# A change to a kernel

A Trainium2 kernel in raw Bass. Each change is traced through the code before it is run; then its result is given, and at the end why.

## The inputs

From the reference program:

~~~python
kernel_name = 'mk_xattn_ffn_d4_seqx_r8_367e93'
~~~

The reference program's inputs, by name, type and shape:

~~~text
x: float32 [4, 512, 128]
ctx_1024: float32 [4, 77, 128]
mask_BxS2_bf1: bool [4, 77]
mask_Bx1xSxS2_fk1: float32 [4, 1, 512, 77]
mask_BxS2_bk0: bool [4, 77]
L0_xattn_Wq: float32 [128, 128]
L0_xattn_bq: float32 [128]
L0_xattn_Wk: float32 [128, 128]
L0_xattn_bk: float32 [128]
L0_xattn_Wv: float32 [128, 128]
L0_xattn_bv: float32 [128]
L0_xattn_Wo: float32 [128, 128]
L0_xattn_bo: float32 [128]
L0_ffn_Wg: float32 [128, 8]
L0_ffn_gamma: float32 [8, 128]
L0_ffn_beta: float32 [8, 128]
L0_ffn_W1: float32 [8, 128, 512]
L0_ffn_b1: float32 [8, 512]
L0_ffn_W2: float32 [8, 512, 128]
L0_ffn_b2: float32 [8, 128]
L1_xattn_ln_x_g: float32 [128]
L1_xattn_ln_x_b: float32 [128]
L1_xattn_ln_l_g: float32 [128]
L1_xattn_ln_l_b: float32 [128]
L1_xattn_qn_g: float32 [64]
L1_xattn_kn_g: float32 [64]
L1_xattn_Wq: float32 [128, 1024]
L1_xattn_Wkv: float32 [128, 2048]
L1_xattn_Wout: float32 [1024, 128]
L1_xattn_bout: float32 [128]
L1_ffn_router_w: float32 [8, 128]
L1_ffn_actor_w1: float32 [50, 128]
L1_ffn_actor_b1: float32 [50]
L1_ffn_actor_w2: float32 [6, 50]
L1_ffn_actor_b2: float32 [6]
L1_ffn_gate_w: float32 [8, 336, 128]
L1_ffn_up_w: float32 [8, 336, 128]
L1_ffn_down_w: float32 [8, 128, 336]
L2_xattn_wq: float32 [128, 128]
L2_xattn_bq: float32 [128]
L2_xattn_wk: float32 [128, 128]
L2_xattn_bk: float32 [128]
L2_xattn_wv: float32 [128, 128]
L2_xattn_bv: float32 [128]
L2_xattn_wo: float32 [128, 128]
L2_xattn_bo: float32 [128]
L2_ffn_P_w: float32 [64, 128]
L2_ffn_U1: float32 [12, 64]
L2_ffn_U2: float32 [12, 64]
L2_ffn_U3: float32 [12, 64]
L2_ffn_W1: float32 [12, 512, 128]
L2_ffn_W2: float32 [12, 128, 512]
L2_ffn_b2: float32 [12, 128]
L3_xattn_ln_gamma: float32 [128]
L3_xattn_ln_beta: float32 [128]
L3_xattn_Wq: float32 [128, 512]
L3_xattn_Wkv: float32 [128, 1024]
L3_xattn_Wout: float32 [512, 128]
L3_ffn_router_w: float32 [128, 8]
L3_ffn_router_b: float32 [8]
L3_ffn_sw1: float32 [128, 256]
L3_ffn_sb1: float32 [256]
L3_ffn_sw2: float32 [256, 128]
L3_ffn_sb2: float32 [128]
L3_ffn_rw1: float32 [8, 128, 256]
L3_ffn_rb1: float32 [8, 256]
L3_ffn_rw2: float32 [8, 256, 128]
L3_ffn_rb2: float32 [8, 128]
~~~

## The kernel

This version passes the check below. Parts that the changes do not touch are left out, as marked.

~~~python
import math
from collections import namedtuple
from contextlib import ExitStack
import concourse.bass as bass
from concourse import mybir
F32 = mybir.dt.float32
F32R = mybir.dt.float32r
U8 = mybir.dt.uint8
U32 = mybir.dt.uint32
ALU = mybir.AluOpType
ACT = mybir.ActivationFunctionType
AX = mybir.AxisListType
P = 128
BATCH, SEQ, KEYS = 4, 512, 77
TILES = BATCH * SEQ // P
TPB = SEQ // P
HALVES = 2
NORM_EPS = 1e-5
# ... lines 19 to 23 left out
ROWS = ["L0_bv", "L0_bo", "L1_bout", "L2_bv", "L2_bo", "L3f_rb", "L1f_b2"]
class Core:
    def __init__(self, nc, ctx, dram, layers):
        self.nc, self.ctx, self.dram, self.layers = nc, ctx, dram, layers
        self.ps = ctx.enter_context(nc.psum_tensor("banks", [P, 8, 512], F32))
        self.spread = {tag: nc.dram_tensor(f"spread_{tag}", (P, P), F32).ap() for tag in ("L0f", "L1f", "L3f")}
        self.resid = self.sb(ctx, "resid", [P, TILES, P])
        self.normT = self.sb(ctx, "normT", [P, TILES * P])
# ... lines 32 to 37 left out
        self.ident = self.sb(ctx, "ident", [P, P])
        self.vecs = self.sb(ctx, "vecs", [P, NVEC])
        self.rows = self.sb(ctx, "rows", [P, len(ROWS), P])
# ... lines 41 to 44 left out
        self.count12 = self.sb(ctx, "count12", [P, 12])
    def sb(self, ctx, name, shape, dt=F32):
        return ctx.enter_context(self.nc.sbuf_tensor(f"sb_{name}", shape, dt))
    def sem(self, name):
        return self.nc.alloc_semaphore(name)
# ... lines 50 to 55 left out
        at = VECS[name][0] + i
# ... lines 57 to 65 left out
    for _ in range(n):
        pe.matmul(c.ps[:, bank, 0:P], c.ident[:], c.ident[:], start=True, stop=True)
class InOrder:
    def __init__(self, eng, sem):
        self.eng, self.sem, self.n = eng, sem, 0
    def __call__(self, ins, base=0):
        self.n += 1
        ins.then_inc(self.sem, 1)
        self.eng.wait_ge(self.sem, base + self.n)
def bcast(ap, dims):
    for i, d in enumerate(dims):
        if d is not None:
# ... lines 78 to 84 stand in the diff
    early = c.ctx.enter_context(ExitStack())
    made = LatentContext(c, early)
    with nc.Block() as block:
        @block.sync
        def _(sp):
            sp.dma_start(c.resid[:], d["x"]).then_inc(x_in, 16)
            sp.dma_start(c.ctxT[:], d["ctxT"]).then_inc(loaded, 16)
            fetch.sync(sp)
            sp.dma_start(c.rows[:], d["rows"]).then_inc(loaded, 16)
            sp.wait_ge(loaded, 32)
        @block.gpsimd
        def _(pool):
# ... lines 97 to 103 left out
            pool.affine_select(out=c.ident[:], in_=c.ident[:], compare_op=ALU.not_equal, fill=1.0, base=0,
                               pattern=[[-1, P]], channel_multiplier=1)
            step(pool.affine_select(out=c.head16[:], in_=c.head16[:], compare_op=ALU.is_ge, fill=0.0, base=0,
                                    pattern=[[-8, 16]], channel_multiplier=1))
            step(pool.affine_select(out=c.head16[:], in_=c.head16[:], compare_op=ALU.is_ge, fill=0.0, base=7,
                                    pattern=[[8, 16]], channel_multiplier=-1))
            step(pool.memset(c.pairsum[0:64, 0:64], 1.0))
# ... lines 111 to 116 stand in the diff
            made.tensor(pe)
            norm.turn(pe, 0, 1)
            norm.turn(pe, 1, 2)
        @block.scalar
        def _(act):
            made.sync(act)
            act.dma_start(c.vecs[:], d["vecs"]).then_inc(vecs_in, 16)
            made.scalar(act, vecs_in)
            norm.roots(act, 0, 3)
            norm.take(act, 0, 1)
            norm.take(act, 1, 2)
# ... lines 128 to 137 left out
class Fetch:
    def __init__(self, c, tag, turn, tiles):
        self.tile, self.sem, self.loads, at = {}, {}, [], 0
        for name, shape, loads in tiles:
# ... lines 142 to 152 left out
    def sync(self, sp):
        for tile, loaded, source in self.loads:
            sp.dma_start(tile, source).then_inc(self.sem[loaded], 16)
# ... lines 156 to 163 stand in the diff
            "stats", "mean", "work", "square", "root", "inverse", "std2"))
        self.stage, self.normT, self.high, self.low = c.norm_stage, c.normT, c.norm_high, c.norm_low
        self.order, self.steps = c.sem(f"{tag}_norm_order"), 0
        self.var_ready, self.std_ready, self.staged, self.turned, self.ready, self.parted = (c.sem(f"{tag}_norm_{n}") for n in (
            "var_ready", "std_ready", "staged", "turned", "ready", "parted"))
        self.kinds = 1 if inner_eps is None else 2
    def step(self, dve, ins):
        self.steps += 1
        ins.then_inc(self.order, 1)
        dve.wait_ge(self.order, self.steps)
    def moments(self, dve, first, last):
        c, at = self.c, slice(first * TPB, last * TPB)
        for n in range(first * TPB, last * TPB):
            ins = dve.bn_stats(self.stats[:, n, :], c.resid[:, n, :])
        self.step(dve, ins)
        me, mo = self.stats[:, at, 1], self.stats[:, at, 4]
        half, gap, spread = (self.work[:, i, at] for i in range(3))
# ... lines 181 to 185 left out
        self.step(dve, dve.scalar_tensor_tensor(out=gap, in0=gap, scalar=0.25, in1=gap, op0=ALU.mult, op1=ALU.mult))
        self.step(dve, dve.tensor_tensor(spread, spread, gap, ALU.add))
        ins = dve.tensor_scalar(self.square[:, 0, at], spread, NORM_EPS, None, ALU.add)
        if self.inner_eps is not None:
            ins = dve.tensor_scalar(self.square[:, 1, at], spread, 1.0 + self.inner_eps, NORM_EPS * self.inner_eps, ALU.mult, ALU.add)
        ins.then_inc(self.var_ready, last - first)
    def roots(self, act, first, last):
        at = slice(first * TPB, last * TPB)
        act.wait_ge(self.var_ready, last)
        act.activation(self.root[:, 0:self.kinds, at], self.square[:, 0:self.kinds, at], ACT.Sqrt).then_inc(self.std_ready, last - first)
    def scales(self, dve, first, last):
        at = slice(first * TPB, last * TPB)
        dve.wait_ge(self.std_ready, last)
        self.step(dve, dve.reciprocal(self.inverse[:, 0:self.kinds, at], self.root[:, 0:self.kinds, at]))
# ... lines 200 to 216 stand in the diff
        out = self.normT[:, b * SEQ:(b + 1) * SEQ]
        if self.gain is None:
            ins = act.activation(out, self.c.ps[:, bank, :], ACT.Copy)
        else:
            ins = act.activation(out, self.c.ps[:, bank, :], ACT.Identity, bias=self.shift, scale=self.gain)
        ins.then_inc(self.ready, 1)
    def part(self, dve, b):
        self.wait(dve, b)
        at = slice(b * SEQ, (b + 1) * SEQ)
        self.step(dve, dve.tensor_copy(self.high[:, at], self.normT[:, at]))
        dve.tensor_tensor(self.low[:, at], self.normT[:, at], self.high[:, at], ALU.subtract).then_inc(self.parted, 1)
    def wait(self, eng, b=BATCH - 1):
        eng.wait_ge(self.ready, b + 1)
    def wait_parts(self, eng, b=BATCH - 1):
        eng.wait_ge(self.parted, b + 1)
# ... lines 232 to 238 stand in the diff
    GROUP = 4
    COLS = P // GROUP if FB == 1 else D
    GROUPS = H // GROUP
    PROBS = TPB
# ... lines 243 to 246 left out
    with ExitStack() as ctx:
# ... lines 248 to 265 left out
        prob, top = c.sb(ctx, f"{tag}_prob", [P, PROBS, H * KEYS]), c.sb(ctx, f"{tag}_top", [P, HALVES, H])
# ... lines 267 to 272 left out
        keep_in, order, prepared, bias_added = (c.sem(f"{tag}_{n}") for n in ("keep_in", "order", "prepared", "bias_added"))
        k_done, kT_ready, kdiag_ready, v_done, v_clear, v_ready = (c.sem(f"{tag}_{n}") for n in (
            "k_done", "kT_ready", "kdiag_ready", "v_done", "v_clear", "v_ready"))
        q_done, q_ready, scored, masked, shifted, exped = (c.sem(f"{tag}_{n}") for n in (
            "q_done", "q_ready", "scored", "masked", "shifted", "exped"))
# ... lines 278 to 282 left out
        if split:
            K_AT, V_AT, TURN = (0,), Y, 4
            BANKS = 4
# ... lines 286 to 294 left out
        with nc.Block() as block:
            @block.sync
            def _(sp):
# ... lines 298 to 303 stand in the diff
                    pool.memset(v_all[:], 0.0).then_inc(v_clear, 1)
                def low_keys(b):
                    member = c.head16[:].rearrange("p (a g) -> p g a", g=GROUP)
                    if b == 0:
                        pool.wait_ge(k_low_ready, 1)
                    pool.tensor_tensor(kdiag_low[:, b, 0].rearrange("p (g a) k -> p g a k", g=GROUP),
                                       bcast(kT_low[:, 0, b * KEYS:(b + 1) * KEYS], [GROUP, H // GROUP, None]),
                                       bcast(member, [None, None, KEYS]), ALU.mult).then_inc(kdiag_low_ready, 1)
                def low_queries(b):
                    pool.wait_ge(q_high_ready, b + 1)
                    pool.tensor_tensor(q_low[:, b % HALVES], qT[:, b % HALVES, 0, :], q_high[:, b % HALVES], ALU.subtract).then_inc(q_low_ready, 1)
                def add_bias(b):
                    at = slice(b * TPB, (b + HALVES) * TPB)
                    pool.tensor_tensor(c.resid[:, at], c.resid[:, at], bcast(c.row(f"{tag}_bo"), [HALVES * TPB, None]), ALU.add).then_inc(bias_added, 1)
# ... lines 318 to 322 left out
                def divide(n):
                    for x in range(2):
                        pool.wait_ge(summed, n * 2 + x + 1)
                        half = slice(x * HALF, (x + 1) * HALF)
                        grid = prob[:, n % PROBS, :].rearrange("p (h k) -> p h k", h=H)[:, half]
                        pool.tensor_tensor(grid, grid, bcast(rsum[:, n % PROBS, half], [None, KEYS]), ALU.mult).then_inc(normed, 1)
# ... lines 329 to 634 left out
    def __init__(self, c, ctx, tag, width, k, tiles=TILES):
        self.c, self.width, self.k, self.tiles = c, width, k, tiles
        self.top = c.sb(ctx, f"{tag}_top", [P, tiles, 8])
        self.place = c.sb(ctx, f"{tag}_place", [P, tiles, 8], U32)
        self.placef = c.sb(ctx, f"{tag}_placef", [P, tiles, 8])
        self.hit = c.sb(ctx, f"{tag}_hit", [P, tiles, width, k])
# ... lines 641 to 658 left out
    def mark(self, dve, step):
        step(dve.tensor_tensor(self.hit[:], bcast(self.c.count12[:, 0:self.width], [self.tiles, None, self.k]),
                               bcast(self.placef[:, :, 0:self.k], [None, self.width, None]), ALU.is_equal))
    def weigh(self, dve, step, weights):
        step(dve.tensor_tensor(self.hit[:], self.hit[:], bcast(weights, [None, self.width, None]), ALU.mult))
# ... lines 664 to 666 left out
    def __init__(self, c, ctx, tag, n, tiles=TILES):
        self.c, self.n = c, n
        self.lead = c.sb(ctx, f"{tag}_lead", [P, tiles])
        self.exps = c.sb(ctx, f"{tag}_exps", [P, tiles, n])
        self.shifted, self.exped = c.sem(f"{tag}_rows_shifted"), c.sem(f"{tag}_rows_exped")
    def vector(self, dve, step, rows, lead=None):
# ... lines 673 to 677 left out
    def shift(self, dve, rows, lead):
        dve.tensor_tensor(self.exps[:], rows, bcast(lead, [None, self.n]), ALU.subtract).then_inc(self.shifted, 1)
    def divide(self, dve, step):
        dve.wait_ge(self.exped, 1)
        step(dve.tensor_reduce(self.lead[:], self.exps[:], AX.X, ALU.add))
        step(dve.reciprocal(self.lead[:], self.lead[:]))
        step(dve.tensor_tensor(self.exps[:], self.exps[:], bcast(self.lead[:], [None, self.n]), ALU.mult))
    def scalar(self, act):
        act.wait_ge(self.shifted, 1)
        act.activation(self.exps[:], self.exps[:], ACT.Exp).then_inc(self.exped, 1)
class TopTwo:
    E, FIRST = 8, 0
    CHOOSE_AT, FINISH_AT = 0, 0
    def __init__(self, c, ctx, norm, fetch):
        self.c, self.norm, self.fetch = c, norm, fetch
        self.wg = fetch.tile["wg"]
        self.rows = c.sb(ctx, "L0f_rows", [P, TILES, self.E])
        self.weight = c.sb(ctx, "L0f_weight", [P, TILES, self.E])
        self.total = c.sb(ctx, "L0f_total", [P, TILES])
        self.own = c.sb(ctx, "L0f_own", [P, P])
        self.top = TopK(c, ctx, "L0f", self.E, 2)
        self.soft = Softmax(c, ctx, "L0f", 2)
        self.scored, self.order = c.sem("L0f_scored"), c.sem("L0f_route_order")
# ... lines 701 to 705 left out
    def scalar(self, act):
        self.soft.scalar(act)
    def rank(self, dve):
        c, norm = self.c, self.norm
        self.step = step = InOrder(dve, self.order)
# ... lines 711 to 715 left out
        step = self.step
        self.soft.vector(dve, step, self.top.top[:, :, 0:2], self.top.top[:, :, 0])
        self.top.spread(dve, step, self.soft.exps[:], self.weight[:])
    def finish(self, dve):
        norm, step = self.norm, self.step
        step(dve.tensor_reduce(self.total[:], self.weight[:], AX.X, ALU.add))
        step(dve.tensor_tensor(self.total[:], self.total[:], norm.inverse[:, 0, :], ALU.mult))
    def add_own(self, dve, n):
        c, norm = self.c, self.norm
# ... lines 725 to 727 left out
    E, FIRST = 8, 0
# ... lines 729 to 732 left out
        self.c, self.fetch = c, fetch
        self.wr, self.a1, self.a2 = (fetch.tile[n] for n in ("wr", "a1", "a2"))
        self.hid = c.sb(ctx, "L1f_hid", [self.HID, TILES * P])
        self.rows = c.sb(ctx, "L1f_rows", [P, TILES, self.E])
# ... lines 737 to 739 left out
        self.top = TopK(c, ctx, "L1f", self.E, self.E)
        self.pick = TopK(c, ctx, "L1f_pick", 8, 1)
        self.soft = Softmax(c, ctx, "L1f", self.E)
        self.scored, self.order = c.sem("L1f_scored"), c.sem("L1f_route_order")
        self.hid_done, self.hid_ready = c.sem("L1f_actor_done"), c.sem("L1f_actor_ready")
# ... lines 745 to 760 left out
    def scalar(self, act):
        self.soft.scalar(act)
        for b in range(BATCH):
            act.wait_ge(self.hid_done, b + 1)
            act.activation(self.hid[:, b * SEQ:(b + 1) * SEQ], self.c.ps[0:self.HID, self.BANKS[b], :], ACT.Gelu_apprx_tanh,
                           bias=self.c.vec("L1f_b1")[0:self.HID]).then_inc(self.hid_ready, 1)
    def rank(self, dve):
        c = self.c
        self.step = step = InOrder(dve, self.order)
# ... lines 770 to 775 left out
        c, step = self.c, self.step
# ... lines 777 to 782 left out
    def finish(self, dve):
        c, step = self.c, self.step
        step(dve.tensor_tensor(self.keep[:], bcast(c.count12[:, 0:self.E], [TILES, None]),
                               bcast(self.pick.placef[:, :, 0], [None, self.E]), ALU.is_le))
        step(dve.tensor_tensor(self.keep[:], self.keep[:], self.top.top[:], ALU.mult))
        self.top.spread(dve, step, self.keep[:], self.weight[:])
class TopProbs:
    E, FIRST = 9, 1
    CHOOSE_AT, FINISH_AT = 0, 0
    def __init__(self, c, ctx, norm, fetch):
        self.c, self.fetch = c, fetch
        self.wr = fetch.tile["wr"]
        self.rows = c.sb(ctx, "L3f_rows", [P, TILES, 8])
        self.weight = c.sb(ctx, "L3f_weight", [P, TILES, 8])
        self.top = TopK(c, ctx, "L3f", 8, 2)
        self.soft = Softmax(c, ctx, "L3f", 8)
        self.scored, self.order = c.sem("L3f_scored"), c.sem("L3f_route_order")
# ... lines 800 to 804 left out
    def scalar(self, act):
        self.soft.scalar(act)
    def rank(self, dve):
        c = self.c
        self.step = step = InOrder(dve, self.order)
# ... lines 810 to 817 left out
    def finish(self, dve):
        self.top.spread(dve, self.step, self.top.top[:, :, 0:2], self.weight[:])
def dense_experts(c, norm, fetch, nxt, tag, router_kind, kind, R, F, lag):
    nc, ps = c.nc, c.ps
# ... lines 822 to 824 left out
    W1, W2 = MM * F * R, F * P
    GAIN, SHIFT = W1 + F, W1 + F + 1
    func = {"relu": ACT.Relu, "gelu": ACT.Gelu, "swiglu": ACT.Silu}[kind]
    SLOTS, HBANKS, YBANKS, SIDE = lag + 1, 4 // MM, (4, 5, 6), 7
    FIRST_PART = 2 * SEQ
    with ExitStack() as ctx:
        route = router_kind(c, ctx, norm, fetch)
        E, FIRST, TURN_AT = route.E, route.FIRST, route.FINISH_AT + 1
        STEPS = E * BATCH
        w1, w2 = (fetch.tile[n] for n in ("w1", "w2"))
        b2 = None if gated else fetch.tile["b2"]
# ... lines 836 to 843 left out
        share, total = c.sb(ctx, f"{tag}_share", [P, HALVES, SEQ]), c.sb(ctx, f"{tag}_summed", [P, BATCH, SEQ])
        w_in, wide_in = [fetch.sem["first"], fetch.sem["second"]], c.pair(f"{tag}_wide_in")
        w1_parted, w2_parted, part_order, shift_done, shift_ready = (c.sem(f"{tag}_{n}") for n in (
            "w1_parted", "w2_parted", "part_order", "shift_done", "shift_ready"))
        hid_done, gate_ready, hid_read, high_ready, hid_ready, out_done, out_read, combined = (c.sem(f"{tag}_{n}") for n in (
            "hid_done", "gate_ready", "hid_read", "high_ready", "hid_ready", "out_done", "out_read", "combined"))
        routed, weight_turned, weight_ready, stored, wide_begun, back, added, weighed = (c.sem(f"{tag}_{n}") for n in (
            "routed", "weight_turned", "weight_ready", "stored", "wide_begun", "back", "added", "weighed"))
# ... lines 852 to 855 left out
        with nc.Block() as block:
# ... lines 857 to 1064 left out
            def _(dve):
# ... lines 1066 to 1124 left out
                def finish(b):
                    dve.wait_ge(back, b + 1)
                    x = c.resid[:, b * TPB:(b + 1) * TPB, :]
                    dve.tensor_tensor(x, ps[:, b, :].rearrange("p (t d) -> p t d", t=TPB), x, ALU.add).then_inc(added, 1)
# ... lines 1129 to 1141 left out
                for s in range(STEPS):
# ... lines 1143 to 1155 left out
                    if s == route.FINISH_AT:
                        route.finish(dve)
                        dve.engine_nop().then_inc(routed, 1)
# ... lines 1159 to 1162 left out
                    if s == STEPS - 2 and nxt is not None:
                        dve.wait_ge(added, 2)
                        nxt.norm.moments(dve, 0, 2)
                        nxt.norm.scales(dve, 0, 2)
# ... lines 1167 to 1172 stand in the diff
        self.c = c
        sb = lambda name, shape, dt=F32: c.sb(ctx, f"L1_{name}", shape, dt)
# ... lines 1175 to 1177 left out
        self.ones, self.all_one, self.top_wide = sb("ones", [P, P], F32R), sb("all_one", [P, 64]), sb("top_wide", [P, P])
        self.cx, self.stage = sb("cx", [KEYS, BATCH, P]), sb("cstage", [KEYS, BATCH, P])
        self.keep, self.keepT = sb("keep", [P, BATCH, KEYS], U8), sb("keepT", [KEYS, BATCH], U8)
        self.stats, self.work = sb("cstats", [KEYS, BATCH, 6]), sb("cwork", [KEYS, 6, BATCH])
        sem = lambda name: c.sem(f"L1_{name}")
        self.ctx_in, self.keep_in, self.order, self.prepared = sem("ctx_in"), sem("keep_in"), sem("corder"), sem("prepared")
        self.var_ready, self.std_ready, self.staged, self.turned, self.ready = (sem(n) for n in ("cvar_ready", "cstd_ready", "cstaged", "cturned", "ctx_ready"))
    def sync(self, sp):
        sp.dma_start(self.cx[:], self.c.dram["ctx"]).then_inc(self.ctx_in, 16)
        sp.dma_start(self.keep[:], self.c.dram["keep_L1"]).then_inc(self.keep_in, 16)
        sp.dma_start(self.keepT[:], self.c.dram["keep_L1T"]).then_inc(self.keep_in, 16)
    def gpsimd(self, pool):
        pool.memset(self.ones[:].bitcast(F32), 1.0)
        pool.memset(self.all_one[:], 1.0)
        pool.memset(self.top_wide[:], 0.0)
# ... lines 1193 to 1197 left out
    def scalar(self, act, vecs_in):
        act.wait_ge(self.var_ready, 1)
        act.activation(self.work[:, 4, :], self.work[:, 3, :], ACT.Sqrt).then_inc(self.std_ready, 1)
        act.wait_ge(vecs_in, 16)
        act.wait_ge(self.turned, 1)
        act.activation(self.cT[:], self.c.ps[:, 0, 0:BATCH * KEYS], ACT.Identity, bias=self.c.vec("L1_xb"), scale=self.c.vec("L1_xg")).then_inc(self.ready, 1)
    def vector(self, dve, vecs_in):
        step = InOrder(dve, self.order)
# ... lines 1206 to 1209 left out
        half, gap, spread, var, std, mean = (self.work[:, i, :] for i in range(6))
# ... lines 1211 to 1236 left out
def latent_attention(c, norm, fetch, nxt, made):
    nc, ps = c.nc, c.ps
    PAIRS, D, CTX = 8, 64, KEYS + 1
    CHUNKS = TPB + 1
# ... lines 1241 to 1245 left out
    for turn in range(TURNS + 1):
# ... lines 1247 to 1253 left out
    with ExitStack() as ctx:
# ... lines 1255 to 1268 left out
        probT, total = c.sb(ctx, "L1_probT", [P, CHUNKS, 2, SEQ]), c.sb(ctx, "L1_total", [P, 2, 2, SEQ])
        rsum, mixedT = fetch.tile["rsum"], c.sb(ctx, "L1_mixedT", [P, SEQ])
        w_in, out_in, w_parted, padded = (c.sem(f"L1_{n}") for n in ("w_in", "out_in", "w_parted", "padded"))
# ... lines 1272 to 1284 left out
        O, SIDE, ELSEWHERE = ps[:, 6, :], 7, {MT: None, KC: 4, NKC: 4, VC: 4, V4: 5, Y: 6, KL: 6}
# ... lines 1286 to 1308 left out
            def _(sp):
                weights = c.dram["L1_w"].rearrange("j p w f -> p j w f")
                sp.dma_start(w_more[:], weights[:, 1:, 0:2]).then_inc(w_in, 16)
                sp.dma_start(wo[:], c.dram["L1_wo"].rearrange("j p d -> p j d")).then_inc(out_in, 16)
                nxt.fetch.sync(sp)
# ... lines 1314 to 1363 left out
                def halves(out, ones_of, moving):
                    for h in range(2):
                        last = pe.matmul(out[HEAD[h]], ones_of(h), moving(h), start=True, stop=True)
                    return last
# ... lines 1368 to 1844 left out
def mixture_addressed(c, norm, fetch, nxt):
# ... lines 1846 to 1851 left out
    with ExitStack() as ctx:
# ... lines 1853 to 1878 left out
        SIDE = 6
# ... lines 1880 to 2132 left out
def program(nc, dram, out, layers=(0, 8)):
    with ExitStack() as ctx:
# ... lines 2135 to 2137 left out
        halves = lambda name, source: [(u, ("first", "second")[u], source(d[name][u])) for u in range(HALVES)]
        flat = lambda w: w.rearrange("r f d -> r (f d)")
        plain = lambda tag, blocks: [(f"w{n}", [P, blocks * P], [(None, "w", d[f"{tag}_w{n}"])]) for n in "kvq"] + [
# ... lines 2141 to 2148 stand in the diff
                     ("wr", [P, 8], [(None, "small", d["L1f_wr"])]), ("a1", [P, 50], [(None, "small", d["L1f_a1"])]), ("a2", [50, 6], [(None, "small", d["L1f_a2"])])]),
            ("L2", plain("L2", 1) + [("masks", [P, TILES, KEYS], [(None, "mask", d["L2_mask"])])]),
            ("L2f", [("pw", [P, 64], [(None, "small", d["L2f_pw"])]), ("u", [64, 36], [(None, "small", d["L2f_u"])]), ("b2", [12, P], [(None, "small", d["L2f_b2"])]),
                     ("w1", [P, HALVES, 4 * P], halves("L2f_w1", lambda w: w))]),
            ("L3", plain("L3", 4)),
# ... lines 2154 to 2162 stand in the diff
            Norm(c, "L2f", 5, split=True),
# ... lines 2164 to 2173 stand in the diff
            lambda *stage: mixture_addressed(c, *stage),
            lambda *stage: cross_attention(c, *stage, "L3", 8, 64, 64 ** -0.5, "barred"),
            lambda *stage: dense_experts(c, *stage, "L3f", TopProbs, "gelu", P, 2, 2),
# ... lines 2177 to 2186 left out
            def _(sp):
                sp.dma_start(out, c.resid[:]).then_inc(stored, 16)
                sp.wait_ge(stored, 16)
def laid_out(i):
# ... lines 2191 to 2202 left out
    rows = np.zeros((len(ROWS), P), np.float32)
    for n, k in enumerate(["L0_xattn_bv", "L0_xattn_bo", "L1_xattn_bout", "L2_xattn_bv", "L2_xattn_bo", "L3_ffn_router_b", "L1_ffn_actor_b2"]):
        rows[n, :a[k].size] = a[k]
    E = 8
    packed = lambda w, b, *more: np.concatenate([w, b.reshape(len(b), -1, P).transpose(0, 2, 1), *(m[:, :, None] for m in more)], 2)
    both = lambda n: np.concatenate([a[f"L3_ffn_s{n}"][None], a[f"L3_ffn_r{n}"]])
    ctx = a["ctx_1024"]
    got = {
# ... lines 2211 to 2215 left out
        **{f"L0_w{n}": a[f"L0_xattn_W{n}"].T for n in "qkv"}, "L0_wo": a["L0_xattn_Wo"].T[:, None],
        **{f"L2_w{n}": a[f"L2_xattn_w{n}"].T for n in "qkv"}, "L2_wo": a["L2_xattn_wo"].T[:, None],
# ... lines 2218 to 2225 stand in the diff
        "L1f_gu": np.stack([a["L1_ffn_gate_w"].transpose(0, 2, 1), a["L1_ffn_up_w"].transpose(0, 2, 1)], 2),
        "L1f_dn": a["L1_ffn_down_w"].transpose(0, 2, 1).reshape(E, 3, 112, P).transpose(0, 2, 1, 3),
# ... lines 2228 to 2236 left out
def kernel(**inputs):
# ... lines 2238 to 2241 left out
    dram = {k: nc.dram_tensor(k, v.shape, mybir.dt.from_np(v.dtype), kind="ExternalInput").ap() for k, v in arrays.items()}
# ... lines 2243 to 2246 left out
~~~

## The check

Each version is built for the chip and then run in the instruction-level simulator with its race detector on. The run must end, and the outputs must be finite and agree with the reference within bounds. A version can fail by a data race, a semaphore race, a deadlock, NaN or inf, wrong values, a read of memory that it has not written, or a refusal by the build. The simulator fills memory that was never written with NaN and refuses most reads of bytes that still belong to an earlier tile.

## Change 1, to the kernel above

~~~diff
--- before.py
+++ after.py
@@ -78,7 +78,7 @@
             ap = ap.unsqueeze(i + 1)
     shape = [ap.shape[0]] + [s if d is None else d for d, s in zip(dims, ap.shape[1:])]
     return ap.broadcast_to(shape)
-def constants(c, norm, fetch):
+def constants(c, norm, fetch, slots):
     nc, d = c.nc, c.dram
     loaded, x_in, built, vecs_in, ident_ready = c.sem("loaded"), c.sem("x_in"), c.sem("built"), c.sem("vecs_in"), c.sem("ident_ready")
     counts = c.ctx.enter_context(nc.sbuf_tensor("counts", [P, 12], mybir.dt.int32))
@@ -111,6 +111,7 @@
             step(pool.memset(c.pairsum[64:128, 64:128], 1.0))
             pool.engine_nop().then_inc(ident_ready, 1)
             made.gpsimd(pool)
+            slots.gpsimd(pool)
         @block.tensor
         def _(pe):
             pe.wait_ge(ident_ready, 1)
@@ -156,8 +157,8 @@
     def wait(self, eng, loaded):
         eng.wait_ge(self.sem[loaded], 16 * sum(load[1] == loaded for load in self.loads))
 class Norm:
-    def __init__(self, c, tag, turn, early=3, inner_eps=None, gain=None, shift=None, split=False):
-        self.early = early
+    def __init__(self, c, tag, turn, early=3, inner_eps=None, gain=None, shift=None, split=False, rows=None):
+        self.early, self.rows = early, rows
         self.c, self.split, self.inner_eps, self.gain, self.shift = c, split, inner_eps, gain, shift
         small = c.norm_small[turn % 2]
         self.stats, self.mean, self.work, self.square, self.root, self.inverse, self.std2 = (small[n] for n in (
@@ -200,17 +201,19 @@
         if self.inner_eps is not None:
             self.step(dve, dve.tensor_tensor(self.std2[:, at], self.root[:, 1, at], self.inverse[:, 0, at], ALU.mult))
     def normalise(self, dve, b):
-        if b >= HALVES:
+        if b >= HALVES and self.rows is None:
             dve.wait_ge(self.turned, b - HALVES + 1)
         for t in range(TPB):
             n = b * TPB + t
-            ins = dve.tensor_scalar(self.stage[:, b % HALVES, t, :], self.c.resid[:, n, :], self.mean[:, n:n + 1],
+            ins = dve.tensor_scalar(self.staged_tile(b, t), self.c.resid[:, n, :], self.mean[:, n:n + 1],
                                     self.inverse[:, self.kinds - 1, n:n + 1], ALU.subtract, ALU.mult)
         ins.then_inc(self.staged, 1)
+    def staged_tile(self, b, t):
+        return self.stage[:, b % HALVES, t, :] if self.rows is None else self.rows.staged(b)[:, t, :]
     def turn(self, pe, b, bank):
         pe.wait_ge(self.staged, b + 1)
         for t in range(TPB):
-            ins = pe.transpose(self.c.ps[:, bank, t * P:(t + 1) * P], self.stage[:, b % HALVES, t, :], self.c.ident[:])
+            ins = pe.transpose(self.c.ps[:, bank, t * P:(t + 1) * P], self.staged_tile(b, t), self.c.ident[:])
         ins.then_inc(self.turned, 1)
     def take(self, act, b, bank):
         act.wait_ge(self.turned, b + 1)
@@ -232,7 +235,7 @@
     def parts(self, a, e):
         return self.high[:, a:e], self.low[:, a:e]
 Following = namedtuple("Following", "norm fetch")
-def cross_attention(c, norm, fetch, nxt, tag, H, D, score_scale, mask):
+def cross_attention(c, norm, fetch, nxt, tag, H, D, score_scale, mask, slots=None):
     nc, ps = c.nc, c.ps
     FB = H * D // P
     HB = H // FB
@@ -298,6 +301,8 @@
                 if mask == "barred":
                     sp.dma_start(keep[:], c.dram[f"{tag}_mask"]).then_inc(keep_in, 16)
                 nxt.fetch.sync(sp)
+                if slots is not None:
+                    slots.sync(sp)
             @block.gpsimd
             def _(pool):
                 if biased:
@@ -1167,6 +1172,301 @@
                         nxt.norm.normalise(dve, 0)
                         nxt.norm.normalise(dve, 1)
                 finish(BATCH - 1)
+                dve.wait_ge(added, BATCH)
+SLOT = P
+BLOCKS = (2 * BATCH * SEQ + 8 * (SLOT - 1)) // SLOT
+WIDE = P + 2
+DEST = BATCH * SEQ + 1
+class Slots:
+    def __init__(self, c, ctx, fetch):
+        nc = c.nc
+        self.rows = fetch.tile["rows"]
+        self.zero = c.sb(ctx, "L0f_zero", [P, WIDE])
+        self.blocks = nc.dram_tensor("L0f_blocks", (BLOCKS * SLOT, WIDE), F32).ap()
+        self.results = nc.dram_tensor("L0f_results", (2 * DEST, P), F32).ap()
+        self.cleared = c.sem("L0f_cleared")
+    def staged(self, b):
+        return self.rows[:, b * TPB:(b + 1) * TPB, 0:P]
+    def gpsimd(self, pool):
+        pool.memset(self.zero[:], 0.0)
+    def sync(self, sp):
+        sp.dma_start(self.blocks.rearrange("(n p) w -> p n w", p=P), bcast(self.zero[:], [BLOCKS, None])).then_inc(self.cleared, 16)
+def sparse_experts(c, norm, fetch, nxt, slots):
+    nc, ps = c.nc, c.ps
+    E, F, BUFS, WBUFS, TALL = 8, 4, 4, 3, BATCH * SEQ // SLOT
+    W1, W2 = F * P + 6, F * P
+    BIAS, GAIN, SHIFT = F * P, F * P + F, F * P + F + 1
+    FACTS = F + 2
+    SCORES, RANKS, SHIFTS = 7, 6, 5
+    XBANKS, HBANKS, YBANKS, BACKS = (0, 1), (2, 3), (4, 5), (6, 7)
+    with ExitStack() as ctx:
+        I32 = mybir.dt.int32
+        sb = lambda name, shape, dt=F32: c.sb(ctx, f"L0f_{name}", shape, dt)
+        sem = lambda name: c.sem(f"L0f_{name}")
+        wg, b2 = (fetch.tile[n] for n in ("wg", "b2"))
+        w1, both = sb("w1", [P, E, W1]), sb("both", [P, WBUFS, W1 + W2])
+        rows, total, own = sb("scores", [P, TILES, E]), sb("total", [P, TILES]), sb("own", [P, P])
+        top, soft = TopK(c, ctx, "L0f", E, 2), Softmax(c, ctx, "L0f", 2)
+        before, ones = sb("before", [P, P]), sb("ones", [P, P])
+        counts = sb("counts", [P, 3, E + TILES, E])
+        counted = counts[:, 2, E:]
+        numbers, number = sb("numbers", [P, BLOCKS + TILES], I32), sb("number", [P, BLOCKS + TILES])
+        block_no, token_no = number[:, 0:BLOCKS], number[:, BLOCKS:]
+        lower, limit = sb("lower", [P, E, E]), sb("limit", [P, TALL])
+        filled, shifted = sb("filled", [P, E, TALL]), sb("shifted", [P, E, E])
+        blocks_of, begin, end = sb("blocks_of", [P, E]), sb("begin", [P, E]), sb("end", [P, E])
+        spot, chosen, slot = sb("spot", [P, TILES, E]), sb("chosen", [P, TILES, 2, E]), sb("slot", [P, TILES, 2])
+        slot_no = sb("slot_no", [P, TILES, 2], I32)
+        expert, expert_no, mine = sb("expert", [P, BLOCKS]), sb("expert_no", [P, BLOCKS], I32), sb("mine", [P, BLOCKS, E])
+        facts, facts_all, fact = sb("facts", [P, FACTS, E]), sb("facts_all", [P, BLOCKS, FACTS, E]), sb("fact", [P, BLOCKS, FACTS])
+        later_rows = sb("later_rows", [P, TILES, WIDE])
+        got = sb("got", [P, BUFS, WIDE])
+        share, dest = sb("share", [P, BLOCKS]), sb("dest", [P, BLOCKS], I32)
+        x, hid, y, out = sb("x", [P, 2, SLOT]), sb("hid", [P, 2, F, SLOT]), sb("y", [P, 2, SLOT]), sb("out", [P, BUFS, P])
+        returned = sb("returned", [P, 2, TILES, P])
+        built, numbered, w_in, copied = sem("built"), sem("numbered"), sem("w_in"), sem("copied")
+        scored, order, shift_done, counts_ready, ranked, placed, tabled, dealt = (sem(n) for n in (
+            "scored", "route_order", "shift_done", "counts_ready", "ranked", "placed", "tabled", "dealt"))
+        both_in = [sem(f"both_in{i}") for i in range(WBUFS)]
+        got_in = [sem(f"got_in{i}") for i in range(BUFS)]
+        sent = [sem(f"sent{i}") for i in range(BUFS)]
+        x_turned, x_ready, hid_done, hid_ready, noted, out_done, y_ready, back, out_ready = (sem(n) for n in (
+            "x_turned", "x_ready", "hid_done", "hid_ready", "noted", "out_done", "y_ready", "back", "out_ready"))
+        back_in, added = [sem(f"back_in{b}") for b in range(BATCH)], sem("added")
+        with nc.Block() as block:
+            @block.sync
+            def _(sp):
+                def load_both(j):
+                    if j >= WBUFS:
+                        sp.wait_ge(out_done, j - WBUFS + 1)
+                    e = sp.value_load(expert_no[0:1, j:j + 1], min_val=0, max_val=E - 1)
+                    sp.dma_start(both[:, j % WBUFS], c.dram["L0f_both"][bass.ds(e, 1)].rearrange("e p w -> p (e w)")).then_inc(both_in[j % WBUFS], 16)
+                sp.dma_start(w1[:], c.dram["L0f_both"][:, :, 0:W1].rearrange("e p w -> p e w")).then_inc(w_in, 16)
+                nxt.fetch.sync(sp)
+                sp.wait_ge(tabled, 1)
+                for j in range(WBUFS):
+                    load_both(j)
+                sp.wait_ge(dealt, 16 * 2 * TILES)
+                for j in range(BLOCKS):
+                    if j >= BUFS:
+                        sp.wait_ge(x_turned, j - BUFS + 1)
+                        sp.wait_ge(noted, j - BUFS + 1)
+                    sp.dma_start(got[:, j % BUFS], slots.blocks[j * SLOT:(j + 1) * SLOT]).then_inc(got_in[j % BUFS], 16)
+                    if j >= BUFS and j - BUFS + WBUFS < BLOCKS:
+                        load_both(j - BUFS + WBUFS)
+                for j in range(BLOCKS - BUFS + WBUFS, BLOCKS):
+                    load_both(j)
+                for i in range(BUFS):
+                    sp.wait_ge(sent[i], 16 * len(range(i, BLOCKS, BUFS)))
+                for b in range(BATCH):
+                    for k in range(2):
+                        at = k * DEST + 1 + b * SEQ
+                        sp.dma_start(returned[:, k, b * TPB:(b + 1) * TPB], slots.results[at:at + SEQ].rearrange("(t p) d -> p t d", p=P)).then_inc(back_in[b], 16)
+            @block.gpsimd
+            def _(pool):
+                pool.iota(numbers[:, 0:BLOCKS], pattern=[[1, BLOCKS]], base=0, channel_multiplier=0)
+                pool.iota(numbers[:, BLOCKS:], pattern=[[P, TILES]], base=1, channel_multiplier=1).then_inc(built, 1)
+                pool.memset(ones[:], 1.0)
+                pool.memset(before[:], 1.0).then_inc(built, 1)
+                pool.wait_ge(built, 2)
+                pool.tensor_copy(number[:], numbers[:]).then_inc(numbered, 1)
+                pool.affine_select(out=before[:], in_=before[:], compare_op=ALU.is_ge, fill=0.0, base=-1,
+                                   pattern=[[1, P]], channel_multiplier=-1).then_inc(numbered, 1)
+                pool.wait_ge(slots.cleared, 16)
+                pool.wait_ge(copied, 1)
+                pool.wait_ge(placed, 1)
+                for n in range(TILES):
+                    for k in range(2):
+                        pool.indirect_dma_start(out=slots.blocks, out_offset=bass.IndirectOffsetOnAxis(ap=slot_no[:, n, k:k + 1], axis=0),
+                                                in_=(slots.rows, later_rows)[k][:, n, :], in_offset=None).then_inc(dealt, 16)
+                for j in range(BLOCKS):
+                    pool.wait_ge(out_ready, j + 1)
+                    pool.indirect_dma_start(out=slots.results, out_offset=bass.IndirectOffsetOnAxis(ap=dest[:, j:j + 1], axis=0),
+                                            in_=out[:, j % BUFS, :], in_offset=None).then_inc(sent[j % BUFS], 16)
+            @block.tensor
+            def _(pe):
+                norm.turn(pe, 2, 0)
+                norm.turn(pe, 3, 1)
+                norm.wait(pe)
+                fetch.wait(pe, "small")
+                for n in range(TILES):
+                    last = pe.matmul(ps[:, SCORES, n * E:(n + 1) * E], c.normT[:, n * P:(n + 1) * P], wg[:], start=True, stop=True)
+                last.then_inc(scored, 1)
+                pe.wait_ge(w_in, 16)
+                for e in range(E):
+                    for f in range(F):
+                        last = pe.matmul(ps[:, SHIFTS, f * E + e:f * E + e + 1], w1[:, e, f * P:(f + 1) * P], w1[:, e, SHIFT:SHIFT + 1], start=True, stop=True)
+                last.then_inc(shift_done, 1)
+                pe.wait_ge(numbered, 2)
+                pe.wait_ge(counts_ready, 1)
+                pe.matmul(ps[:, RANKS, 0:P], before[:], counted.rearrange("p n e -> p (n e)"), start=True, stop=False)
+                pe.matmul(ps[:, RANKS, 0:P], ones[:], counts[:, 1, E - 1:E - 1 + TILES].rearrange("p n e -> p (n e)"), start=False, stop=True)
+                pe.matmul(ps[:, RANKS, P:P + E], ones[:], counts[:, 1, E - 1 + TILES, :], start=True, stop=True).then_inc(ranked, 1)
+                def turn_rows(j):
+                    pe.wait_ge(got_in[j % BUFS], 16 * (j // BUFS + 1))
+                    if j >= 2:
+                        pe.wait_ge(x_ready, j - 1)
+                    pe.transpose(ps[:, XBANKS[j % 2], 0:SLOT], got[:, j % BUFS, 0:P], c.ident[:]).then_inc(x_turned, 1)
+                def hidden(j):
+                    pe.wait_ge(x_ready, j + 1)
+                    pe.wait_ge(both_in[j % WBUFS], 16 * (j // WBUFS + 1))
+                    if j >= 2:
+                        pe.wait_ge(hid_ready, (j - 1) * F)
+                    for f in range(F):
+                        pe.matmul(ps[:, HBANKS[j % 2], f * SLOT:(f + 1) * SLOT], both[:, j % WBUFS, f * P:(f + 1) * P], x[:, j % 2, :],
+                                  start=True, stop=True).then_inc(hid_done, 1)
+                def result(j):
+                    if j >= 2:
+                        pe.wait_ge(y_ready, j - 1)
+                    for f in range(F):
+                        pe.wait_ge(hid_ready, j * F + f + 1)
+                        last = pe.matmul(ps[:, YBANKS[j % 2], 0:SLOT], both[:, j % WBUFS, W1 + f * P:W1 + (f + 1) * P], hid[:, j % 2, f, :],
+                                         start=(f == 0), stop=(f == F - 1))
+                    last.then_inc(out_done, 1)
+                def turn_result(j):
+                    pe.wait_ge(y_ready, j + 1)
+                    if j >= 2:
+                        pe.wait_ge(out_ready, j - 1)
+                    pe.transpose(ps[:, BACKS[j % 2], 0:P], y[:, j % 2, :], c.ident[:]).then_inc(back, 1)
+                turn_rows(0)
+                turn_rows(1)
+                hidden(0)
+                for j in range(BLOCKS):
+                    if j + 2 < BLOCKS:
+                        turn_rows(j + 2)
+                    if j + 1 < BLOCKS:
+                        hidden(j + 1)
+                    result(j)
+                    if j > 0:
+                        turn_result(j - 1)
+                turn_result(BLOCKS - 1)
+                nxt.norm.turn(pe, 0, 0)
+                nxt.norm.turn(pe, 1, 1)
+            @block.scalar
+            def _(act):
+                act.preload_act_table_set("sqrt_and_others")
+                norm.roots(act, norm.early, BATCH)
+                norm.take(act, 2, 0)
+                norm.take(act, 3, 1)
+                act.activation(later_rows[:, :, 0:P], slots.rows[:, :, 0:P], ACT.Copy).then_inc(copied, 1)
+                soft.scalar(act)
+                def take_rows(j):
+                    act.wait_ge(x_turned, j + 1)
+                    if j >= 2:
+                        act.wait_ge(hid_done, (j - 1) * F)
+                    act.activation(x[:, j % 2, :], ps[:, XBANKS[j % 2], 0:SLOT], ACT.Copy, scale=fact[:, j, F + 1:F + 2]).then_inc(x_ready, 1)
+                def activate(j):
+                    if j >= 2:
+                        act.wait_ge(out_done, j - 1)
+                    act.wait_ge(hid_done, (j + 1) * F)
+                    for f in range(F):
+                        act.activation(hid[:, j % 2, f, :], ps[:, HBANKS[j % 2], f * SLOT:(f + 1) * SLOT], ACT.Relu, bias=fact[:, j, f:f + 1]).then_inc(hid_ready, 1)
+                act.wait_ge(tabled, 2)
+                take_rows(0)
+                take_rows(1)
+                activate(0)
+                for j in range(BLOCKS):
+                    if j + 2 < BLOCKS:
+                        take_rows(j + 2)
+                    if j + 1 < BLOCKS:
+                        activate(j + 1)
+                act.preload_act_table_set("sqrt_and_others")
+                nxt.norm.roots(act, 0, 2)
+                nxt.norm.take(act, 0, 0)
+                nxt.norm.take(act, 1, 1)
+            @block.vector
+            def _(dve):
+                step = InOrder(dve, order)
+                norm.moments(dve, norm.early, BATCH)
+                dve.memset(counts[:], 0.0)
+                dve.tensor_tensor(lower[:], bcast(c.count12[:, 0:E], [E, None]), bcast(c.count12[:, 0:E], [None, E]), ALU.is_lt)
+                norm.scales(dve, norm.early, BATCH)
+                norm.normalise(dve, 2)
+                norm.normalise(dve, 3)
+                dve.wait_ge(numbered, 1)
+                dve.tensor_scalar(limit[:], block_no[:, 0:TALL], float(SLOT), None, ALU.mult)
+                dve.tensor_copy(slots.rows[:, :, P + 1], token_no)
+                dve.tensor_scalar(later_rows[:, :, P + 1], token_no, float(DEST), None, ALU.add)
+                dve.wait_ge(scored, 1)
+                step(dve.tensor_tensor(rows[:], ps[:, SCORES, 0:TILES * E].rearrange("p (n e) -> p n e", n=TILES), bcast(norm.std2[:], [None, E]), ALU.mult))
+                top.find(dve, step, rows)
+                soft.shift(dve, top.top[:, :, 0:2], top.top[:, :, 0])
+                top.mark(dve, step)
+                step(dve.tensor_reduce(counted, top.hit[:], AX.X, ALU.add))
+                for gap, old, new in ((1, 2, 0), (2, 0, 1), (4, 1, 0), (8, 0, 1)):
+                    step(dve.tensor_tensor(counts[:, new, E:], counts[:, old, E:], counts[:, old, E - gap:E - gap + TILES], ALU.add))
+                dve.engine_nop().then_inc(counts_ready, 1)
+                soft.divide(dve, step)
+                dve.tensor_copy(slots.rows[:, :, P], soft.exps[:, :, 0])
+                dve.tensor_copy(later_rows[:, :, P], soft.exps[:, :, 1])
+                dve.wait_ge(ranked, 1)
+                step(dve.tensor_tensor(filled[:], bcast(ps[:, RANKS, P:P + E], [None, TALL]), bcast(limit[:], [E, None]), ALU.is_gt))
+                step(dve.tensor_reduce(blocks_of[:], filled[:], AX.X, ALU.add))
+                step(dve.tensor_tensor(shifted[:], lower[:], bcast(blocks_of[:], [E, None]), ALU.mult))
+                step(dve.tensor_reduce(begin[:], shifted[:], AX.X, ALU.add))
+                step(dve.scalar_tensor_tensor(out=spot[:], in0=bcast(begin[:], [TILES, None]), scalar=float(SLOT),
+                                              in1=ps[:, RANKS, 0:P].rearrange("p (n e) -> p n e", n=TILES), op0=ALU.mult, op1=ALU.add))
+                step(dve.tensor_tensor(chosen[:], top.hit[:].rearrange("p n e k -> p n k e"), bcast(spot[:], [None, 2, None]), ALU.mult))
+                step(dve.tensor_reduce(slot[:], chosen[:], AX.X, ALU.add))
+                dve.tensor_copy(slot_no[:], slot[:]).then_inc(placed, 1)
+                step(dve.tensor_tensor(end[:], begin[:], blocks_of[:], ALU.add))
+                step(dve.tensor_tensor(mine[:], bcast(end[:], [BLOCKS, None]), bcast(block_no, [None, E]), ALU.is_le))
+                step(dve.tensor_reduce(expert[:], mine[:], AX.X, ALU.add))
+                step(dve.tensor_scalar(expert[:], expert[:], float(E - 1), None, ALU.min))
+                dve.tensor_copy(expert_no[:], expert[:]).then_inc(tabled, 1)
+                dve.wait_ge(w_in, 16)
+                dve.wait_ge(shift_done, 1)
+                dve.tensor_tensor(facts[:, 0:F, :], ps[:, SHIFTS, 0:F * E].rearrange("p (f e) -> p f e", e=E),
+                                  w1[:, :, BIAS:BIAS + F].rearrange("p e f -> p f e"), ALU.add)
+                dve.tensor_copy(facts[:, F, :], b2[:])
+                dve.tensor_copy(facts[:, F + 1, :], w1[:, :, GAIN])
+                step(dve.tensor_tensor(mine[:], bcast(expert[:], [None, E]), bcast(c.count12[:, 0:E], [BLOCKS, None]), ALU.is_equal))
+                step(dve.tensor_tensor(facts_all[:], bcast(mine[:], [None, FACTS, None]), bcast(facts[:], [BLOCKS, None, None]), ALU.mult))
+                dve.tensor_reduce(fact[:], facts_all[:], AX.X, ALU.add).then_inc(tabled, 1)
+                step(dve.tensor_reduce(total[:], soft.exps[:], AX.X, ALU.add))
+                step(dve.tensor_tensor(total[:], total[:], norm.inverse[:, 0, :], ALU.mult))
+                for n in range(TILES):
+                    step(dve.tensor_scalar(own[:], c.resid[:, n, :], norm.mean[:, n:n + 1], total[:, n:n + 1], ALU.subtract, ALU.mult))
+                    step(dve.tensor_tensor(c.resid[:, n, :], c.resid[:, n, :], own[:], ALU.add))
+                def note(j):
+                    dve.wait_ge(got_in[j % BUFS], 16 * (j // BUFS + 1))
+                    dve.tensor_copy(share[:, j:j + 1], got[:, j % BUFS, P:P + 1])
+                    dve.tensor_copy(dest[:, j:j + 1], got[:, j % BUFS, P + 1:P + 2]).then_inc(noted, 1)
+                def add_bias(j):
+                    dve.wait_ge(out_done, j + 1)
+                    if j >= 2:
+                        dve.wait_ge(back, j - 1)
+                    dve.tensor_scalar(y[:, j % 2, :], ps[:, YBANKS[j % 2], 0:SLOT], fact[:, j, F:F + 1], None, ALU.add).then_inc(y_ready, 1)
+                def weigh(j):
+                    dve.wait_ge(back, j + 1)
+                    if j >= BUFS:
+                        dve.wait_ge(sent[j % BUFS], 16 * (j // BUFS))
+                    dve.tensor_scalar(out[:, j % BUFS], ps[:, BACKS[j % 2], 0:P], share[:, j:j + 1], None, ALU.mult).then_inc(out_ready, 1)
+                dve.wait_ge(tabled, 2)
+                note(0)
+                for j in range(BLOCKS):
+                    if j + 1 < BLOCKS:
+                        note(j + 1)
+                    add_bias(j)
+                    if j > 0:
+                        dve.wait_ge(noted, j)
+                        weigh(j - 1)
+                dve.wait_ge(noted, BLOCKS)
+                weigh(BLOCKS - 1)
+                def finish(b):
+                    dve.wait_ge(back_in[b], 32)
+                    at = slice(b * TPB, (b + 1) * TPB)
+                    step(dve.tensor_tensor(c.resid[:, at], c.resid[:, at], returned[:, 0, at], ALU.add))
+                    dve.tensor_tensor(c.resid[:, at], c.resid[:, at], returned[:, 1, at], ALU.add).then_inc(added, 1)
+                finish(0)
+                finish(1)
+                dve.wait_ge(added, 2)
+                nxt.norm.moments(dve, 0, 2)
+                nxt.norm.scales(dve, 0, 2)
+                nxt.norm.normalise(dve, 0)
+                nxt.norm.normalise(dve, 1)
+                finish(2)
+                finish(3)
                 dve.wait_ge(added, BATCH)
 class LatentContext:
     def __init__(self, c, ctx):
@@ -2141,8 +2441,7 @@
             ("wo", [P, blocks, P], [(None, "w", d[f"{tag}_wo"])])]
         fetches = [Fetch(c, tag, i, tiles) for i, (tag, tiles) in enumerate((
             ("L0", plain("L0", 1)),
-            ("L0f", [("w1", [P, HALVES, 4 * P + 6], halves("L0f_w1", lambda w: w)), ("w2", [P, HALVES, 4 * P], halves("L0f_w2", flat)),
-                     ("wg", [P, 8], [(None, "small", d["L0f_wg"])]), ("b2", [P, 8], [(None, "small", d["L0f_b2"])])]),
+            ("L0f", [("rows", [P, TILES, WIDE], []), ("wg", [P, 8], [(None, "small", d["L0f_wg"])]), ("b2", [P, 8], [(None, "small", d["L0f_b2"])])]),
             ("L1", [("first", [P, 2, P], [(None, "first", weights[:, 0, 0:2])]), ("values", [P, 8, P], [(None, "values", weights[:, :, 2])]),
                     ("rsum", [P, SEQ], [])]),
             ("L1f", [("w1", [P, HALVES, 2 * 336], halves("L1f_gu", lambda w: w.rearrange("d g f -> d (g f)"))), ("w2", [112, HALVES, 3 * P], halves("L1f_dn", flat)),
@@ -2154,9 +2453,10 @@
             ("L3f", [("w1", [P, HALVES, 2 * P + 2], halves("L3f_w1", lambda w: w)), ("w2", [P, HALVES, 2 * P], halves("L3f_w2", flat)),
                      ("wr", [P, 8], [(None, "small", d["L3f_wr"])]), ("b2", [P, 9], [(None, "small", d["L3f_b2"])])]),
         ))]
+        slots = Slots(c, ctx, fetches[1])
         norms = [
             Norm(c, "L0", 0),
-            Norm(c, "L0f", 1, inner_eps=1e-6, split=True),
+            Norm(c, "L0f", 1, inner_eps=1e-6, rows=slots),
             Norm(c, "L1", 2, early=2, inner_eps=1e-5, gain=c.vec("L1_lg"), shift=c.vec("L1_lb"), split=True),
             Norm(c, "L1f", 3, early=2, split=True),
             Norm(c, "L2", 4, early=2),
@@ -2164,10 +2464,10 @@
             Norm(c, "L3", 6, inner_eps=1e-5, gain=c.vec("L3_g"), shift=c.vec("L3_b")),
             Norm(c, "L3f", 7, split=True),
         ]
-        made, early = constants(c, norms[layers[0]], fetches[layers[0]])
+        made, early = constants(c, norms[layers[0]], fetches[layers[0]], slots)
         steps = [
-            lambda *stage: cross_attention(c, *stage, "L0", 16, 8, 8 ** -0.5, None),
-            lambda *stage: dense_experts(c, *stage, "L0f", TopTwo, "relu", P, 4, 2),
+            lambda *stage: cross_attention(c, *stage, "L0", 16, 8, 8 ** -0.5, None, slots),
+            lambda *stage: sparse_experts(c, *stage, slots),
             lambda *stage: latent_attention(c, *stage, made),
             lambda *stage: dense_experts(c, *stage, "L1f", Sampled, "swiglu", 112, 3, 2),
             lambda *stage: cross_attention(c, *stage, "L2", 16, 8, 8 ** -0.5, "scaled"),
@@ -2218,8 +2518,9 @@
         "L2_mask": a["mask_Bx1xSxS2_fk1"].reshape(TILES, P, KEYS).transpose(1, 0, 2),
         "keep_L1": np.broadcast_to(a["mask_BxS2_bf1"], (P, BATCH, KEYS)), "keep_L1T": a["mask_BxS2_bf1"].T,
         "L3_mask": np.broadcast_to(a["mask_BxS2_bk0"], (P, BATCH, KEYS)),
-        "L0f_wg": a["L0_ffn_Wg"], "L0f_w1": packed(a["L0_ffn_W1"], a["L0_ffn_b1"], a["L0_ffn_gamma"], a["L0_ffn_beta"]), "L0f_b2": a["L0_ffn_b2"].T,
-        "L0f_w2": a["L0_ffn_W2"].reshape(E, 4, P, P).transpose(0, 2, 1, 3),
+        "L0f_wg": a["L0_ffn_Wg"], "L0f_b2": a["L0_ffn_b2"].T,
+        "L0f_both": np.concatenate([packed(a["L0_ffn_W1"], a["L0_ffn_b1"], a["L0_ffn_gamma"], a["L0_ffn_beta"]),
+                                    a["L0_ffn_W2"].reshape(E, 4, P, P).transpose(0, 2, 1, 3).reshape(E, P, 4 * P)], 2),
         "L1_w": np.stack([a["L1_xattn_Wq"].reshape(P, 8, P), a["L1_xattn_Wkv"][:, :1024].reshape(P, 8, P), a["L1_xattn_Wkv"][:, 1024:].reshape(P, 8, P)], 2).transpose(1, 0, 2, 3),
         "L1_wo": a["L1_xattn_Wout"].reshape(8, P, P),
         "L1f_wr": a["L1_ffn_router_w"].T, "L1f_a1": a["L1_ffn_actor_w1"].T, "L1f_a2": a["L1_ffn_actor_w2"].T,
~~~

### Trace

**1. Hunks in order.**
- `constants` takes `slots` and appends `slots.gpsimd(pool)`, a memset of the SBUF tile `zero` [128,130].
- `Norm` gains `rows`. With it, `normalise` skips the `turned` wait, and `normalise` and `turn` use `rows[:, 4b+t, 0:128]`.
- `cross_attention` L0 ends its SP queue with a broadcast DMA of `zero` into DRAM `blocks`, +16 on `cleared`.
- New `Slots` and `sparse_experts`: BLOCKS = (4096+1016)//128 = 39, WIDE 130, DEST 2049, PSUM banks 0–7, new semaphores, indirect scatters, `value_load`.
- The L0f fetch becomes `rows`, `wg`, `b2`. The L0f norm loses `split`. The steps are rewired.
- The host builds `L0f_both` [8,128,518+512].

**2. Memset of `zero`.** `pool.memset(self.zero[:], 0.0)` carries no increment. Its reader is the SP DMA in the next `nc.Block()`. The passing code treats `ones`, `all_one` and `top_wide` alike, but that proves nothing. The order depends on what a block's exit emits, which is not printed. This stays open.

**3. Dropped `turned` wait.** Each b now has its own four tiles of `rows` (0–3 up to 12–15), so no staging slot is reused. The wait guarded only that reuse.

**4. ACT copy into `later_rows`.** It reads `rows[:, :, 0:P]`. Just before it, `take(act, 3, 1)` waits `turned >= 4`, which follows `staged >= 4`. All four normalise writes are therefore complete. Pool waits `copied` before scattering.

**5. PE banks before the loop.**
- SCORES (7) is read by DVE after `scored`. SHIFTS (5) is read after `shift_done`. RANKS (6) is read after `ranked`.
- RANKS: the group on columns 0:128 closes before the `start=True` matmul on 128:136. The Trainium skill, "PSUM — Partial Sum Buffer", states that such a start clears written-bits and not data, so the sum survives.
- Is YBANK 5 overwritten before `facts` is read? `result(1)` needs `hid_ready`, which comes from ACT after `tabled >= 2`. That increment sits on the `fact` reduce, after a `step`, which is after the `facts` op. Closed.
- BACKS 6 and 7 follow the same chain through `y_ready`.

**6. Prefix counts.** `counted` is plane 2, rows 8..23. The gaps run 1 (2→0), 2 (0→1), 4 (1→0), 8 (0→1), so plane 1 holds the inclusive prefix over tiles. Rows 0..7 are the memset zeros. Slice 7:23 gives the exclusive prefix and row 23 gives the total. Rank = earlier partitions in the tile plus all earlier tiles. This is unique per expert, and the total number of blocks is at most 39.

**7. DVE reads of its own earlier writes, before the loop.**
- The memset of `counts` and `lower` are followed by the `step` inside `scales`.
- `limit` and the token columns are followed by `step(rows)`.
- The `soft.exps` copies are followed by `step(filled)`.
- The three unstepped `facts` writes are followed by `step(mine … is_equal)` before `facts_all` reads them.
- `tabled` has two increments, both on DVE and in order. SP waits for 1 and ACT and DVE wait for 2. DVE does not wait for 1 before the second increment, but several `step` waits lie between the two.
- Lines of `top.find` are left out.

**8. Pool set-up.** The first iota has no increment, and the second iota plus the `before` memset give `built` = 2. Both increments are needed for the wait at 2. `numbered >= 1` is met by `tensor_copy(number)`, which is issued first. The `affine_select` adds the second increment with no wait between them. The Trainium skill, "GPSIMD Engine Reference", says that an instruction completes when all eight cores are done and that each core runs its queue in order. The copy therefore completes first.

**9. Scatter into `blocks`.** Pool waits `cleared >= 16`, `copied` and `placed`, then issues
`indirect_dma_start(out=slots.blocks, out_offset=…slot_no[:, n, k:k + 1]…).then_inc(dealt, 16)`
32 times, for n = 0..15 and k = 0,1.
- No wait lies between trip (0,0) and trip (0,1), or between any later pair.
- Each names the whole `blocks` tensor as its destination.
- By step 6 the rows actually written are disjoint, so the bytes do not collide.
- Whether the detector judges by declared extent or by resolved rows is not printed.
- SP waits for the full 512, which only all 32 completions can give.

**10. Scatter into `results`: do destinations repeat?** Only 4096 of the 39×128 = 4992 slot rows are filled. The other 896 keep the zeros from `cleared`, so column P+1 reads 0 and `dest` is 0 for them. Tokens are numbered from `base=1`, which makes row 0 of `results` a dump row.
- Every partly filled block and every unused block writes row 0. At most 39 blocks can be used, and 896 padding rows need at least 7 blocks' worth of rows, so several blocks carry padding.
- Pool's only wait before scatter j is `out_ready >= j+1`. That comes from `weigh(j)`, which waits `sent[j % 4] >= 16*(j // 4)`, that is, for scatter j−4 only.
- For j = 37 this is `sent[1] >= 144`, which covers scatter 33. For j = 38 it is `sent[2] >= 144`, which covers scatter 34.
- Scatters j−1, j−2 and j−3 may still be in flight when j is issued.
- The last block cannot be full unless all 39 are used. In either case the tail blocks or the experts' last blocks hold padding. With about 512 picks per expert, roughly 36 blocks are used, so 36, 37 and 38 are all padding and each writes row 0.

The Trainium skill, "DMA: Bandwidth & Descriptors", states that two DMAs on the same engine and queue are not ordered, that only the completion semaphore orders them, and that indices must be unique within one scatter. Scatters 37 and 38 therefore write the same 512 DRAM bytes with nothing ordering them. Row 0 is never read back, since `at` starts at 1, so the values are unharmed. The write–write overlap remains.

**11. Main loop waits.**
- `got` slot reuse: j = 4 waits `x_turned >= 1` and `noted >= 1`.
- `both` slot reuse: `load_both(3)` waits `out_done >= 1`, issued after got(4). `result(0)` and what PE issues before it need, of these loads, only got(0) to got(2), both(0) and both(1), all issued before got(4), so there is no cycle. PE's `turn_rows(j+2)` needs got(j+2), which SP issues after `load_both(j)`. That load needs `result(j−3)`, which is already done.
- Loads cover j = 0..2, then 3..37 (from j = 4..38), then 38. All are present.
- `dest[j]` is ordered through `noted >= j+1`, then `weigh(j)`, then `out_ready`.
- The final `sent` waits are 160, 160, 160 and 144.

**12. Return and space.** Rows 1..2048 and 2050..4097 of `results` are each written once, and `back_in[b] >= 32` covers both reads. New SBUF per partition: `w1` 16576 B, `both` 12360 B, `returned` 16384 B, `later_rows` 8320 B, `facts_all` 7488 B. The dense layer's buffers go, and the full total cannot be formed from the printed lines.

**13. Weighing.** No deadlock, unwritten read or arithmetic fault was found. Build acceptance of `value_load`, the indirect DMA forms and the semaphore count cannot be confirmed from the printed lines. The earliest candidates are the `zero` hand-off (step 2) and the back-to-back scatters into `blocks` (step 9), both conditional. The overlap on row 0 of `results` (step 10) is present on every schedule for any plausible routing. The forecast is a data race on DRAM between unordered indirect scatters.

Verdict before the run: it fails with a data race (chance of passing: 27 in 100).

### Result

The version failed with a data race.

~~~text
RaceCondition: Single-core race (core 0)
WRITE(L0f_results) without proper synchronization with prior op WRITE(L0f_results) that updates L0f_sent3 to 80, but this WRITE only waited on L0f_sent3 >= 64 since its last clear or decrement (64 increments before that are not counted). Both are SDMA packets (numbered per (queue, engine) ring, over the whole run, in the order their producers registered them): prior is packets on SWDGE queue 0 (qPoolDynamic) engines 9,10,11,12,13,14,15 (#51 on engine 0); current is packets on SWDGE queue 0 (qPoolDynamic) engines 1,2,3,4,5,6,7,8,9,10,11,12,13,14,15 (#54 on engine 0): the two DMAs spray these by [cut]
Prior Instruction I-2762 :  PL DMACopy out=[dt.float32@L0f_results_set:[[128, 4098], [1, 128]]] in=[dt.float32@sb_L0f_out_set+384:[[512, 128], [1, 128]], dt.int32@sb_L0f_dest_set+19:[[39, 128], [1, 1]], R[Pool_last_index_2760]] queue=qPoolDynamic mode=Copy oob_is_err=True cce_op=AluOpType.bypass single_packet=False ant_dge_precooked=False  update:S[L0f_sent3]+=16
Current Instruction I-2774 :  PL DMACopy out=[dt.float32@L0f_results_set:[[128, 4098], [1, 128]]] in=[dt.float32@sb_L0f_out_set+256:[[512, 128], [1, 128]], dt.int32@sb_L0f_dest_set+22:[[39, 128], [1, 1]], R[Pool_last_index_2772]] queue=qPoolDynamic mode=Copy oob_is_err=True cce_op=AluOpType.bypass single_packet=False ant_dge_precooked=False  update:S[L0f_sent2]+=16
~~~

## Trying a fix

Step 10. The message's `dest` columns 19 (`sent3` to 80) and 22 (`sent2`) are scatters j = 19 and 22; its bound `sent3 >= 64` covers only j = 15. Their padding shares row 0 of `L0f_results`. Separate dump rows per partition and buffer cure this and keep the overlap.

~~~diff
--- before.py
+++ after.py
@@ -1177,5 +1177,6 @@
 BLOCKS = (2 * BATCH * SEQ + 8 * (SLOT - 1)) // SLOT
 WIDE = P + 2
-DEST = BATCH * SEQ + 1
+DEST = BATCH * SEQ
+DUMP = 4 * P
 class Slots:
     def __init__(self, c, ctx, fetch):
@@ -1184,5 +1185,5 @@
         self.zero = c.sb(ctx, "L0f_zero", [P, WIDE])
         self.blocks = nc.dram_tensor("L0f_blocks", (BLOCKS * SLOT, WIDE), F32).ap()
-        self.results = nc.dram_tensor("L0f_results", (2 * DEST, P), F32).ap()
+        self.results = nc.dram_tensor("L0f_results", (DUMP + 2 * DEST, P), F32).ap()
         self.cleared = c.sem("L0f_cleared")
     def staged(self, b):
@@ -1261,10 +1262,10 @@
                 for b in range(BATCH):
                     for k in range(2):
-                        at = k * DEST + 1 + b * SEQ
+                        at = DUMP + k * DEST + b * SEQ
                         sp.dma_start(returned[:, k, b * TPB:(b + 1) * TPB], slots.results[at:at + SEQ].rearrange("(t p) d -> p t d", p=P)).then_inc(back_in[b], 16)
             @block.gpsimd
             def _(pool):
                 pool.iota(numbers[:, 0:BLOCKS], pattern=[[1, BLOCKS]], base=0, channel_multiplier=0)
-                pool.iota(numbers[:, BLOCKS:], pattern=[[P, TILES]], base=1, channel_multiplier=1).then_inc(built, 1)
+                pool.iota(numbers[:, BLOCKS:], pattern=[[P, TILES]], base=0, channel_multiplier=1).then_inc(built, 1)
                 pool.memset(ones[:], 1.0)
                 pool.memset(before[:], 1.0).then_inc(built, 1)
@@ -1386,6 +1387,6 @@
                 dve.wait_ge(numbered, 1)
                 dve.tensor_scalar(limit[:], block_no[:, 0:TALL], float(SLOT), None, ALU.mult)
-                dve.tensor_copy(slots.rows[:, :, P + 1], token_no)
-                dve.tensor_scalar(later_rows[:, :, P + 1], token_no, float(DEST), None, ALU.add)
+                dve.tensor_scalar(slots.rows[:, :, P + 1], token_no, float(DUMP), None, ALU.add)
+                dve.tensor_scalar(later_rows[:, :, P + 1], token_no, float(DUMP + DEST), None, ALU.add)
                 dve.wait_ge(scored, 1)
                 step(dve.tensor_tensor(rows[:], ps[:, SCORES, 0:TILES * E].rearrange("p (n e) -> p n e", n=TILES), bcast(norm.std2[:], [None, E]), ALU.mult))
@@ -1432,5 +1433,5 @@
                     dve.wait_ge(got_in[j % BUFS], 16 * (j // BUFS + 1))
                     dve.tensor_copy(share[:, j:j + 1], got[:, j % BUFS, P:P + 1])
-                    dve.tensor_copy(dest[:, j:j + 1], got[:, j % BUFS, P + 1:P + 2]).then_inc(noted, 1)
+                    dve.tensor_tensor(dest[:, j:j + 1], got[:, j % BUFS, P + 1:P + 2], token_no[:, j % BUFS:j % BUFS + 1], ALU.max).then_inc(noted, 1)
                 def add_bias(j):
                     dve.wait_ge(out_done, j + 1)
~~~

Padding gets row 128*(j % 4)+p, unique within a scatter and among four neighbours; scatter j-4 is awaited before j. Real rows start at 512, so `max` leaves them alone, and results holds 4608 rows. No semaphore or SBUF tile is added. The risks are the fp32-to-int32 `tensor_tensor` form and a later fault after block 22, such as the return or the next layer. The address arithmetic closes the reported race. Chance of passing: 77 in 100.

The patched version passed the check.

The run confirms that separate dump rows remove the reported overlap and that `ALU.max` into the int32 `dest` builds; it was not run on a chip. The patch makes the padding rows distinct within one scatter as well as between scatters that may be in flight together; the message reports only the second kind of repeat. It adds no wait, keeps four buffers in flight and gives up only 510 more rows of `results`. `DUMP = 4 * P` must grow if `BUFS` does. No hunk was tested alone.

## Why change 1 failed

The deciding rule is in the Trainium skill, "DMA: Bandwidth & Descriptors": only the completion semaphore orders the writes of two DMAs, and sharing a queue does not. Nothing protected these lines before the change, which brings in `results` and its scatters.

The message prints no row; row 0 follows from the distinct rows of real tokens.

By the code the checker alone objects: the failing version's read-back starts at `k * DEST + 1`, so row 0 is never read, and the same page says a repeated row keeps one writer's data. Not run on a chip.

The trace in hindsight. The forecast was right, and step 10 decided it. Its pair, 37 and 38, rested on a guess at the routing; the message names an earlier pair.

Step 2 rested on unprinted block-exit behaviour, step 9 on unprinted detector behaviour, and step 13 ranked both as earlier candidates. The patched version keeps the `zero` hand-off and the 32 unwaited scatters into `blocks`, so neither is a fault in the simulator, and the detector likely judges resolved rows. The build doubts of step 13 are settled, since the kernel built.

To carry over. When a change scatters padded blocks by indirect DMA with several scatters in flight, work out the index that a padding row receives. Check that it is unique within each scatter and across all scatters that no completion-semaphore wait separates, even when the row is never read.
